# A change to a kernel

A Trainium2 kernel in raw Bass. Each change is traced through the code before it is run; then its result is given, and at the end why.

## The inputs

From the reference program:

~~~python
kernel_name = 'mk_xattn_ffn_d2_seqx_r4_0a30f8'
~~~

The reference program's inputs, by name, type and shape:

~~~text
x: float32 [16, 112, 256]
ctx_1024: float32 [16, 375, 256]
mask_BxS_bk1: bool [16, 112]
L0_xattn_Wq: float32 [256, 1024]
L0_xattn_Wk: float32 [256, 1024]
L0_xattn_Wv: float32 [256, 1024]
L0_xattn_Wo: float32 [1024, 256]
L0_xattn_bo: float32 [256]
L0_ffn_gate_w: float32 [2, 256]
L0_ffn_w1: float32 [2, 256, 1024]
L0_ffn_b1: float32 [2, 1024]
L0_ffn_w2: float32 [2, 1024, 256]
L0_ffn_b2: float32 [2, 256]
L0_ffn_sw1: float32 [256, 1024]
L0_ffn_sb1: float32 [1024]
L0_ffn_sw2: float32 [1024, 256]
L0_ffn_sb2: float32 [256]
L1_ffn_weight_int8: int8 [256, 256]
L1_ffn_weight_scale: float32 [256, 1]
L1_ffn_bias: float32 [256]
~~~

## The kernel

This version passes the check below. Parts that the changes do not touch are left out, as marked.

~~~python
from contextlib import ExitStack
import concourse.bass as bass
from concourse import mybir
F32 = mybir.dt.float32
F32R = mybir.dt.float32r
BF16 = mybir.dt.bfloat16
I8 = mybir.dt.int8
U8 = mybir.dt.uint8
I32 = mybir.dt.int32
ALU = mybir.AluOpType
ACT = mybir.ActivationFunctionType
AX = mybir.AxisListType
P = 128
# ... lines 14 to 20 left out
def split_products(pairs):
    (a_hi, a_lo), (b_hi, b_lo) = pairs
    return ((a_hi, b_hi), (a_hi, b_lo), (a_lo, b_hi))
def positive(value):
    return value > 0 if isinstance(value, int) else True
def build_program(nc, x, ctx_t, ctx_n, row_mask, wq, wk, wv, wo, bo, gate, ffn_up, ffn_b1, ffn_down, ffn_b2,
                  w_int8, w_scale, q_bias, out):
    S, B, D = x.shape
    KT = D // P
    C = ctx_n.shape[1]
    CP = C + C % 2
    JT = 3
    CJ = C // JT
    INNER = wq.shape[2]
    DH = 64
    H = INNER // DH
    HH = H // 2
    PAIRS = HH // 2
    HID = ffn_up.shape[3]
    MT = HID // P
    SCALE = DH ** -0.5
    XSCALE = D ** -0.5
    assert JT * CJ == C and CJ <= P and S <= P and INNER == 2 * 512 and H * S <= 4 * 512
    GB = 4
    NG = B // GB
# ... lines 46 to 52 stand in the diff
        def sem(name):
            return ctx.enter_context(nc.semaphore(name))
        bank = [ctx.enter_context(nc.psum_tensor(f"bank{i}", [P, 512], F32)) for i in range(8)]
        bank_b = [bank[6 + i][:, :].bitcast(BF16) for i in range(2)]
        heads_bank = [bank[6], bank[7]]
        x_all = sb("x_all", [S, B, D])
        ident = sb("ident", [P, P])
        ident_b = sb("ident_b", [P, P], BF16)
        bo_row = sb("bo_row", [S, D])
        xn_t = sb("xn_t", [P, KT, B, S])
        class Norm:
            def __init__(self, name, n):
                self.stats = sb(f"{name}_stats", [S, n, 6])
                self.moments = sb(f"{name}_moments", [S, n, 2])
                self.var = sb(f"{name}_var", [S, n])
# ... lines 68 to 71 left out
                self.step = sem(f"{name}_step")
        norm1, norm2, norm3, norm4 = Norm("norm1", B), Norm("norm2", 1), Norm("norm3", GB), Norm("norm4", B)
        b1_col = sb("b1_col", [P, 3, MT])
        b2_part = sb("b2_part", [P, 3, KT])
        b2_col = sb("b2_col", [P, KT])
        gate_in = sb("gate_in", [P, KT, 2])
        gate_diff = sb("gate_diff", [P, KT])
        gate_rep = sb("gate_rep", [P, KT, P])
        mask_words = sb("mask_words", [S, B // 4], I32)
        mask_u8 = mask_words[:, :].bitcast(U8)
        mask_bias = sb("mask_bias", [S, B])
        neg_max = sb("neg_max", [S, 4])
        row_sum = sb("row_sum", [S, 4])
        row_rcp = sb("row_rcp", [S, 4])
        xn = [sb(f"xn{i}", [S, D])[:, :] for i in range(2)]
# ... lines 87 to 94 stand in the diff
            up_hi[e] = sb(f"up_hi{e}", [P, KT, HID], F32R, stack)
            up_lo[e] = sb(f"up_lo{e}", [P, KT, HID], F32R, stack)
            down_hi[e] = sb(f"down_hi{e}", [P, MT, D], F32R, stack)
            down_lo[e] = sb(f"down_lo{e}", [P, MT, D], F32R, stack)
        ffn_weights(SHARED, ctx)
        with ExitStack() as attn:
            wq_sb = sb("wq_sb", [P, KT, INNER], F32, attn)
            wk_hi, wk_lo = (sb(f"wk_{n}", [P, KT, INNER], F32R, attn) for n in ("hi", "lo"))
            wv_hi, wv_lo = (sb(f"wv_{n}", [P, KT, INNER], F32R, attn) for n in ("hi", "lo"))
            ctx_raw = sb("ctx_raw", [P, KT, CP], F32, attn)
            ctx_hi, ctx_lo = (sb(f"ctx_{n}", [P, KT, CP], F32R, attn) for n in ("hi", "lo"))
            k_stack, q_parts = [None, None], [None, None]
            k_stack[0] = sb("k_stack0", [P, HH, CP], F32R, attn)
            q_parts[0] = sb("q_parts0", [P, 2, 2, PAIRS, S], F32R, attn)
            wo_sb = sb("wo_sb", [P, H // 2, D], F32, attn)
            k_stack[1] = sb("k_stack1", [P, HH, CP], F32R, attn)
            q_parts[1] = sb("q_parts1", [P, 2, 2, PAIRS, S], F32R, attn)
# ... lines 112 to 118 stand in the diff
        ring_t = [r[:, JT * D:JT * D + KT * CP].rearrange("p (k c) -> p k c", k=KT) for r in ring]
        with ExitStack() as ffn:
            xs_hi, xs_lo = ([sb(f"xs_{n}{e}", [P, KT, GT], F32R, ffn) for e in range(3)] for n in ("hi", "lo"))
            not_one = sb("not_one", [P, GT], F32, ffn)
            hid = [sb(f"hid{i}", [P, GT], F32, ffn) for i in range(2)]
            hid_hi, hid_lo = ([sb(f"hid_{n}{i}", [P, GT], F32R, ffn) for i in range(3)] for n in ("hi", "lo"))
            y_t = sb("y_t", [P, KT, GT], F32, ffn)
            xn_more = sb("xn_more", [P, 2 * D], F32, ffn)
            xn += [xn_more[0:S, i * D:(i + 1) * D] for i in range(2)]
            ffn_weights(EXPERT0, ffn)
            ffn_weights(EXPERT1, ffn)
        spare = [r[:, JT * D + KT * CP:] for r in stage]
        energy = [r[0:S, 0:C] for r in spare]
        attn_p = energy
        y_flat = y_t[:, :, :].rearrange("p k n -> p (k n)")
        xq_t = [y_flat[:, i * KT * S:(i + 1) * KT * S].rearrange("p (k s) -> p k s", k=KT) for i in range(2)]
        attn_t = [r[0:CJ, 0:JT * S].rearrange("p (j s) -> p j s", j=JT) for r in (xn_more, y_flat[:, 2 * KT * S:])]
        x_biased = sb("x_biased", [S, B, D])
        ratio = [sb(f"ratio{i}", [S, GB * D]) for i in range(2)]
        xi = [sb(f"xi{i}", [S, GB, D], BF16) for i in range(2)]
        xi_t = [sb(f"xi_t{i}", [P, 2 * GB, S], BF16) for i in range(2)]
        wi = sb("wi", [P, KT, D], BF16)
        abs_row = sb("abs_row", [S, 1])
        abs_all = sb("abs_all", [S, 1])
        x_scale_rcp = sb("x_scale_rcp", [S, 1])
        x_scale = sb("x_scale", [S, 1])
        ratio_scale = sb("ratio_scale", [S, B])
        ratio_shift = sb("ratio_shift", [S, B])
        mean_rstd = sb("mean_rstd", [S, B])
        result = [r[0:S, 0:GB * D] for r in ring]
# ... lines 149 to 154 stand in the diff
        stage_loaded = [sem(f"stage_loaded{i}") for i in range(2)]
        weights_hi = sem("weights_hi")
        weights_split = sem("weights_split")
        ctx_loaded = sem("ctx_loaded")
        ctx_rounded = sem("ctx_rounded")
        ctx_split = sem("ctx_split")
        consts = sem("consts")
        pool_step = sem("pool_step")
        xn_ready = [sem(f"xn_ready{i}") for i in range(3)]
        xn_turned = [sem(f"xn_turned{i}") for i in range(3)]
        xn_t_ready = [sem(f"xn_t_ready{i}") for i in range(3)]
        q_doubled = sem("q_doubled")
        bo_added = sem("bo_added")
        proj_ready = [sem(f"proj_ready{i}") for i in range(2)]
        proj_used = [sem(f"proj_used{i}") for i in range(2)]
        hi_ready = sem("hi_ready")
        scores_ready = sem("scores_ready")
        max_ready = sem("max_ready")
        exp_ready = sem("exp_ready")
        rcp_ready = sem("rcp_ready")
        probs_ready = sem("probs_ready")
        turned_ready = sem("turned_ready")
# ... lines 177 to 182 stand in the diff
        gate_ready = sem("gate_ready")
        not_one_ready = sem("not_one_ready")
        xs_step = sem("xs_step")
        xs_ready = sem("xs_ready")
        up_ready = sem("up_ready")
        relu_ready = sem("relu_ready")
        hid_rounded = sem("hid_rounded")
        hid_ready = sem("hid_ready")
        down_ready = sem("down_ready")
        y_ready = sem("y_ready")
        y_turned = sem("y_turned")
        y_added = sem("y_added")
        ring_n_loaded = [sem(f"ring_n_loaded{i}") for i in range(4)]
        ring_t_loaded = [sem(f"ring_t_loaded{i}") for i in range(4)]
        energy_ready = sem("energy_ready")
# ... lines 198 to 226 left out
        WO_STEP = 4
# ... lines 228 to 240 left out
        def split_unit(first, project, u, c, s):
            if s == 0:
                return None if first and c == 0 else (u, HH - 1, c)
            return (u + 1, s - 1, 1 - c) if project else None
        def halves(b, last):
            return [(0, 2 * b, True, b), (1, 2 * b + 1, not last, b + 1)]
        PIECES = []
        for c in range(2):
            for src, hi, lo in ((wk, wk_hi, wk_lo), (wv, wv_hi, wv_lo)):
                half = slice(512 * c, 512 * c + 512)
                PIECES.append((src[:, :, half], hi[:, :, half], lo[:, :, half],
                               stage[len(PIECES) % 2][:, 1024 * c:1024 * c + 1024]
                               .rearrange("p (a b) -> p a b", a=KT)))
        FFN_PIECE = len(PIECES)
        for e in range(3):
            for src, hi, lo in ((ffn_up[e], up_hi[e], up_lo[e]), (ffn_down[e], down_hi[e], down_lo[e])):
# ... lines 257 to 263 stand in the diff
            def load_piece(i):
                src, _, _, place = PIECES[i]
                if i >= FFN_PIECE:
                    eng.wait_ge(weights_split, i - 1)
                eng.dma_start(place, src).then_inc(half_loaded[i] if i < FFN_PIECE else stage_loaded[i % 2], 16)
            def load_wq(c):
                half = slice(512 * c, 512 * c + 512)
                eng.dma_start(wq_sb[:, :, half], wq[:, :, half]).then_inc(wq_loaded[c], 16)
            eng.dma_start(x_all[:, 0:GB, :], x[:, 0:GB, :]).then_inc(x_loaded[0], 16)
            eng.wait_ge(consts, 1)
            eng.dma_start(ctx_raw[:, :, 0:C], ctx_t[0]).then_inc(ctx_loaded, 16)
            load_piece(0)
            load_wq(0)
            load_piece(1)
            load_piece(2)
            load_wq(1)
            eng.dma_start(bo_row[:, :], bo.rearrange("(a n) -> a n", a=1).broadcast_to([S, D])) \
               .then_inc(bo_loaded, 16)
            load_piece(3)
# ... lines 283 to 285 left out
            eng.dma_start(wo_sb[:, :, :], wo).then_inc(wo_loaded, 16)
# ... lines 287 to 289 left out
                    here, there = slice(DH * e, DH * e + DH), slice(DH - DH * e, 2 * DH - DH * e)
                    eng.dma_start(q_parts[c][there, e].bitcast(F32), q_parts[c][here, e].bitcast(F32)) \
                       .then_inc(q_doubled, 16)
            def batch(b):
                double_q(2 * b + 1, 1)
                double_q(2 * b + 2, 0)
                eng.wait_ge(ctx_split, b + 2)
                eng.dma_start(ctx_raw[:, :, 0:C], ctx_t[b + 2]).then_inc(ctx_loaded, 16)
            double_q(0, 0)
            load_piece(FFN_PIECE)
            load_piece(FFN_PIECE + 1)
            batch(0)
            eng.dma_start(b1_col[:, :, :], ffn_b1).then_inc(small_loaded, 16)
            eng.dma_start(b2_part[:, :, :], ffn_b2).then_inc(small_loaded, 16)
            eng.dma_start(gate_in[:, :, :], gate).then_inc(small_loaded, 16)
# ... lines 305 to 323 stand in the diff
                eng.dma_start(ring_t[r][:, :, 0:C], ctx_t[b]).then_inc(ring_t_loaded[r], 16)
            eng.wait_ge(weights_split, len(PIECES))
            for r in range(4):
                load_ring_t(r, r)
                load_ring_n(r, r)
            with eng.Fori(1, B // 4) as q:
                for r in range(4):
                    eng.wait_ge(energy_ready, 4 * q + r - 3)
                    load_ring_t(4 * q + r, r)
                    eng.wait_ge(mix_ready, 4 * q + r - 3)
                    load_ring_n(4 * q + r, r)
            for i in range(NG):
                for j in range(2):
                    if (i, j) in VECTOR_SUMS:
                        eng.wait_ge(vector_result_ready, VECTOR_SUMS.index((i, j)) + 1)
# ... lines 339 to 341 left out
                    eng.dma_start(out[:, b:b + 2, :], result[i][:, 2 * D * j:2 * D * j + 2 * D]
# ... lines 343 to 345 left out
        def _(eng):
# ... lines 347 to 357 left out
            def batch(b, last=False):
                for c, u, project, _ in halves(b, last):
                    for s in range(HH):
                        g, r = HH * u + s, s % 4
# ... lines 362 to 364 left out
                        eng.tensor_tensor(probs[r][:, :], probs[r][:, :], row_rcp[:, r:r + 1].broadcast_to([S, C]),
# ... lines 366 to 385 left out
            for i in range(NG):
                for j in range(2):
# ... lines 388 to 391 left out
                    half = result[i][:, 2 * D * j:2 * D * j + 2 * D]
# ... lines 393 to 395 left out
        def _(eng):
            def piece_hi(i):
                _, hi, _, place = PIECES[i]
                if i < FFN_PIECE:
                    eng.wait_ge(half_loaded[i], 16)
                else:
                    eng.wait_ge(stage_loaded[i % 2], 16 * ((i - FFN_PIECE) // 2 + 1))
                eng.activation(hi, place, ACT.Copy).then_inc(weights_hi, 1)
            def tokens_out(which, b, psum):
                eng.wait_ge(xn_turned[which], b + 1)
                eng.activation(xn_t[:, :, b, :], psum[:, 0:KT * S].rearrange("p (k s) -> p k s", k=KT), ACT.Copy) \
                   .then_inc(xn_t_ready[which], 1)
            def unit(f, k, cf):
                eng.wait_ge(proj_ready[k % 2], unit_count(f, k))
                if k == Q_UNIT:
                    ps = bank[0][:, 0:PAIRS * S].rearrange("p (a s) -> p a s", a=PAIRS)
                    for e in range(2):
                        rows = slice(DH * e, DH * e + DH)
                        q = eng.activation(q_parts[cf][rows, e, 0], ps[rows], ACT.Copy, scale=SCALE)
                    q.then_inc(hi_ready, 1)
                elif k < V_UNIT:
                    for e in range(2):
                        rows = slice(DH * e, DH * e + DH)
                        o = eng.activation(k_stack[cf][rows, 2 * (k - K_UNIT) + e, :], bank[k % 2][rows, 0:CP],
                                           ACT.Copy)
                    o.then_inc(hi_ready, 1)
                else:
                    eng.activation(v_sb[cf][:, k - V_UNIT, :], bank[k % 2][0:CJ, :], ACT.Copy) \
# ... lines 424 to 430 stand in the diff
                eng.wait_ge(turned_ready, g + 1)
                eng.activation(probs_t[1][:, :, :], bank[5][0:CJ, 0:JT * S].rearrange("p (j s) -> p j s", j=JT),
                               ACT.Copy).then_inc(probs_t_ready[1], 1)
            def batch(b, first=False, last=False):
                for c, u, project, _ in halves(b, last):
                    for s in range(HH):
                        g = HH * u + s
                        r = (HH * c + s) % 4
                        leaving = split_unit(first, project, u, c, s)
                        if leaving:
                            unit(*leaving)
                        if s == NORM_STEP + 1 and c == 0 and not last:
                            tokens_out(0, b + 1, heads_bank[1])
                        if s == NORM_STEP + 1 and c == 1 and not first:
                            tokens_out(1, b - 1, heads_bank[0])
                        if s == 3 and not (first and c == 0):
                            heads_out(u - 1, 1 - c)
                        eng.wait_ge(max_ready, g + 1)
                        eng.activation(probs[r][:, :], bank[2 + s % 2][0:S, 0:C], ACT.Exp,
                                       bias=neg_max[:, r:r + 1], accum_out=row_sum[:, r:r + 1]) \
                           .then_inc(exp_ready, 1)
                        if s % 2 == 1 and not (first and c == 0 and s < 2):
# ... lines 453 to 458 stand in the diff
            tokens_out(0, 0, heads_bank[0])
            piece_hi(1)
            for k in range(4):
                unit(0, k, 0)
            piece_hi(2)
            unit(0, 4, 0)
            piece_hi(3)
            for k in range(V_UNIT, 8):
                unit(0, k, 0)
            batch(0, first=True)
            with eng.Fori(1, B - 1) as b:
                batch(b)
            batch(B - 1, last=True)
            probs_out(B * H - 1)
            heads_out(2 * B - 1, 1)
            def group_out(g):
                for i in range(2):
                    eng.wait_ge(xn_turned[2], 2 * g + i + 1)
                    for j in range(2):
                        o = eng.activation(xn_t[:, :, GB * g + 2 * i + j, :],
                                           bank[6 + i][:, j * KT * S:(j + 1) * KT * S]
                                           .rearrange("p (k s) -> p k s", k=KT), ACT.Copy)
                    o.then_inc(xn_t_ready[2], 1)
            def query(t, j):
                eng.activation(xq_t[j % 2], xn_t[:, :, t, :], ACT.Copy, scale=XSCALE).then_inc(query_ready, 1)
# ... lines 484 to 494 left out
            def attn_out(t, j, tail=False):
                eng.wait_ge(p2_turned, t + 1)
                eng.activation(attn_t[j % 2], attention_banks(j, tail)[1][0:CJ, 0:JT * S]
                               .rearrange("p (j s) -> p j s", j=JT), ACT.Copy).then_inc(p2_t_ready, 1)
            def relus(g, first=False):
                t0 = GB * (g - 1)
                for n in range(STAGES):
# ... lines 502 to 516 left out
                    if first and n in SPLIT_STAGES:
                        piece_hi(EXPERT_PIECE + SPLIT_STAGES.index(n))
                    if first and n == TOKENS_STAGE:
                        tokens_out(1, B - 1, heads_bank[0])
# ... lines 521 to 549 left out
            def ratios(i):
                if i >= 2:
                    eng.wait_ge(clip_ready, i - 1)
                for j in range(GB // 2 if i == 0 else 0, GB):
                    b = GB * i + j
                    o = eng.activation(ratio[i % 2][:, j * D:(j + 1) * D], x_all[:, b, :], ACT.Identity,
                                       scale=ratio_scale[:, b:b + 1], bias=ratio_shift[:, b:b + 1])
                o.then_inc(ratio_ready, 1)
            def xi_out(i):
# ... lines 559 to 561 left out
                eng.activation(xi_t[i % 2][:, :, :], bank_b[i % 2][:, 0:2 * GB * S]
                               .rearrange("p (a s) -> p a s", a=2 * GB), ACT.Copy).then_inc(xi_t_ready, 1)
# ... lines 564 to 570 left out
        def _(eng):
            def piece_lo(i):
                _, hi, lo, place = PIECES[i]
                eng.wait_ge(weights_hi, i + 1)
                eng.tensor_tensor(lo, place, hi.bitcast(F32), ALU.subtract).then_inc(weights_split, 1)
            def split_ctx(b):
                if not (isinstance(b, int) and b == 0):
# ... lines 578 to 580 left out
                eng.tensor_tensor(ctx_lo[:, :, :], ctx_raw[:, :, :], ctx_hi[:, :, :].bitcast(F32), ALU.subtract) \
# ... lines 582 to 615 left out
            def normalise(which, norm, b, j, dest):
                return eng.tensor_scalar(dest, x_all[:, b, :], norm.moments[:, j, 0:1],
                                         norm.rstd[:, bass.ds(j, 1)], ALU.subtract, ALU.mult) \
# ... lines 619 to 624 left out
            def unit_lo(f, k, cf):
                eng.wait_ge(hi_ready, hi_count(f, k))
                if k == Q_UNIT:
                    ps = bank[0][:, 0:PAIRS * S].rearrange("p (a s) -> p a s", a=PAIRS)
                    for e in range(2):
                        rows = slice(DH * e, DH * e + DH)
                        q = eng.scalar_tensor_tensor(out=q_parts[cf][rows, e, 1], in0=ps[rows], scalar=SCALE,
                                                     in1=q_parts[cf][rows, e, 0].bitcast(F32),
                                                     op0=ALU.mult, op1=ALU.subtract)
                    q.then_inc(proj_used[0], 1)
                else:
                    for e in range(2):
                        here, there = slice(DH * e, DH * e + DH), slice(DH - DH * e, 2 * DH - DH * e)
                        h = 2 * (k - K_UNIT) + e
                        o = eng.tensor_tensor(k_stack[cf][there, h, :], bank[k % 2][here, 0:CP],
                                              k_stack[cf][here, h, :].bitcast(F32), ALU.subtract)
                    o.then_inc(proj_used[k % 2], 1)
            def rcp(g, r):
                eng.wait_ge(exp_ready, g + 1)
                eng.reciprocal(row_rcp[:, r:r + 1], row_sum[:, r:r + 1]).then_inc(rcp_ready, 1)
            def probs_out(g):
# ... lines 646 to 651 stand in the diff
                   .then_inc(x_added, 1)
            def split_shared(g):
                src = xn_t[:, :, bass.ds(GB * g, GB), :].rearrange("p k b s -> p k (b s)")
                eng.tensor_copy(xs_hi[SHARED][:, :, :], src).then_inc(xs_step, 1)
                eng.wait_ge(xs_step, 3 * g + 1)
                eng.tensor_tensor(xs_lo[SHARED][:, :, :], src, xs_hi[SHARED][:, :, :].bitcast(F32), ALU.subtract) \
                   .then_inc(xs_ready, 1)
            def choose_experts(g):
                eng.wait_ge(gate_ready, g + 1)
                eng.tensor_scalar(not_one[:, :], (bank[1] if isinstance(g, int) and g == 0 else bank[5])[:, 0:GT], 0.0, None, ALU.is_le).then_inc(not_one_ready, 1)
            def batch(b, first=False, last=False):
                for c, u, project, bf in halves(b, last):
                    for s in range(HH):
                        g = HH * u + s
                        n = HH * c + s
# ... lines 667 to 670 left out
                        eng.wait_ge(scores_ready, g + 1)
                        eng.tensor_reduce(neg_max[:, n % 4:n % 4 + 1], bank[2 + s % 2][0:S, 0:C], AX.X, ALU.max,
                                          negate=True).then_inc(max_ready, 1)
                        leaving = split_unit(first, project, u, c, s)
                        if leaving and leaving[1] < V_UNIT:
                            unit_lo(*leaving)
                        if project and c == 1 and s == 0:
                            eng.wait_ge(proj_ready[1], unit_count(u, 7))
                            split_ctx(b + 1)
                        if s == WO_STEP + 1 and not (first and c == 0):
                            eng.wait_ge(bo_added, b if c == 0 else b + 1)
                            x_update(b - 1 if c == 0 else b, u - 1, 1 - c)
                        if s == WO_STEP and c == 0 and not last:
                            normalise(0, norm1, b + 1, b + 1, xn[0])
                        if first:
# ... lines 686 to 693 stand in the diff
                            split_shared(0)
                        if last and c == 1 and s == 4:
                            choose_experts(0)
                        if s % 2 == 0 and not (first and n < 2):
                            probs_out(g - 2)
            def norm2_waits(b, c, s):
                if (c, s) == (0, WO_STEP + 2):
                    eng.wait_ge(x_added, 2 * b + 2)
                if (c, s) == (0, WO_STEP + 3):
                    eng.wait_ge(norm2.step, (2 + NORM_OPS) * b + 1)
            def norm2_steps(b, c, s):
                base = (2 + NORM_OPS) * b
                if (c, s) == (0, WO_STEP + 2):
                    norm_stats(norm2, 0, b)
                if (c, s) == (0, WO_STEP + 3):
# ... lines 709 to 735 left out
                unit_lo(0, k, 0)
            piece_lo(2)
            norm_batches(norm1, 2 + NORM_OPS, 1, GB - 1)
            batch(0, first=True)
            with eng.Fori(1, B - 1) as b:
                batch(b)
            eng.wait_ge(small_loaded, 16 * SMALL_LOADS)
            eng.tensor_tensor(gate_diff[:, :], gate_in[:, :, 1], gate_in[:, :, 0], ALU.subtract).then_inc(gate_step, 1)
            eng.tensor_tensor(b2_col[:, :], b2_part[:, 0, :], b2_part[:, 1, :], ALU.add).then_inc(gate_step, 1)
            eng.wait_ge(gate_step, 2)
            eng.tensor_tensor(b2_col[:, :], b2_col[:, :], b2_part[:, 2, :], ALU.add).then_inc(gate_step, 1)
            eng.tensor_copy(gate_rep[:, :, :], gate_diff[:, :].rearrange("p (k a) -> p k a", a=1)
                            .broadcast_to([P, KT, P])).then_inc(gate_step, 1)
            eng.tensor_scalar(mask_bias[:, :], mask_u8, 1.0, NEG_BIG, ALU.subtract, ALU.mult).then_inc(mask_ready, 1)
            batch(B - 1, last=True)
# ... lines 751 to 756 stand in the diff
                    x_update(B - 1, 2 * B - 1, 1)
                    eng.wait_ge(x_added, 2 * B)
                    norm_stats(norm2, 0, B - 1)
                    eng.wait_ge(norm2.step, base + 1)
                    norm_moments(norm2, 0)
                if NORM2_STAGE <= n < NORM2_STAGE + 3:
                    i = 5 * (n - NORM2_STAGE)
                    for i in range(i, min(i + 5, NORM_OPS)):
                        norm_op(norm2, base + 2, i, slice(0, 1))
                if n == NORM2_STAGE + 3:
                    eng.wait_ge(norm2.step, base + 2 + NORM_OPS)
                    normalise(1, norm2, B - 1, 0, xn[1])
            def mask_expert0(g):
                eng.wait_ge(not_one_ready, g + 1)
                eng.wait_ge(xs_ready, 3 * g + 1)
# ... lines 772 to 776 left out
            def mask_expert1(g):
                eng.wait_ge(xs_ready, 3 * g + 2)
                for part in (xs_hi, xs_lo):
                    o = eng.tensor_tensor(part[EXPERT1][:, :, :], part[SHARED][:, :, :].bitcast(F32),
                                          part[EXPERT0][:, :, :].bitcast(F32), ALU.subtract)
# ... lines 782 to 789 left out
            def update(t, j, tail=False):
                eng.wait_ge(mix_ready, t + 1)
                eng.wait_ge(rcp2_ready, t + 1)
                eng.scalar_tensor_tensor(out=x_all[:, t, :], in0=attention_banks(j, tail)[2][0:S, 0:D],
# ... lines 794 to 802 left out
            def hidden(g, first=False, last=False):
                t0 = GB * (g - 1)
                for n in range(STAGES):
                    if not first:
                        norm3_waits(g - 1, n)
                        for j in attending(n, 1):
                            largest(t0 + j, j)
                        for j in attending(n, 2):
                            rcp2(t0 + j, j)
                        for j in attending(n, 4):
                            update(t0 + j, j)
                    eng.wait_ge(relu_ready, STAGES * g + n + 1)
                    eng.tensor_copy(hid_hi[n % 3][:, :], hid[n % 2][:, :]).then_inc(hid_rounded, 1)
                    eng.wait_ge(hid_rounded, STAGES * g + n + 1)
                    eng.tensor_tensor(hid_lo[n % 3][:, :], hid[n % 2][:, :], hid_hi[n % 3][:, :].bitcast(F32),
                                      ALU.subtract).then_inc(hid_ready, 1)
                    if first:
# ... lines 820 to 826 stand in the diff
                    if not first:
                        if n == UPDATE_STAGE:
                            y_update(g - 1)
                        norm3_steps(g - 1, n)
                        for j in attending(n, 4):
                            eng.wait_ge(x2_added, t0 + j + 1)
                            last_stats(t0 + j)
                    if n == GATE_STAGE + 1 and not last:
                        choose_experts(g + 1)
                    if n == MT + 2 and not last:
                        split_shared(g + 1)
                    if n == 2 * MT + 2 and not last:
                        mask_expert0(g + 1)
                if first:
                    eng.wait_ge(xn_t_ready[1], B)
                if not last:
# ... lines 843 to 901 left out
            for i in range(NORM_OPS):
# ... lines 903 to 905 left out
                if i == 10:
                    eng.wait_ge(extreme_step, 2 * B)
                    for e in range(2):
                        eng.tensor_tensor(extreme[:, e, :], extreme[:, e, :], norm4.moments[:, :, 0],
                                          ALU.subtract).then_inc(extreme_step, 1)
# ... lines 911 to 928 left out
                   .then_inc(scale_step, 1)
            def ratio_of(b):
                return eng.tensor_scalar(ratio[0][:, b * D:(b + 1) * D], x_all[:, b, :], norm4.moments[:, b, 0:1],
                                         ratio_scale[:, b:b + 1], ALU.subtract, ALU.mult)
            eng.wait_ge(scale_step, 6)
            for b in range(GB // 2):
                ratio_of(b).then_inc(clipped, 1)
            def quantise(i):
                eng.wait_ge(ratio_ready, i + 1)
                eng.wait_ge(clipped, GB // 2 + i)
                eng.tensor_scalar(ratio[i % 2][:, :], ratio[i % 2][:, :], QMAX, -QMAX - 1.0, ALU.min, ALU.max) \
                   .then_inc(clipped, 1)
                eng.wait_ge(clipped, GB // 2 + i + 1)
                if i >= 2:
                    eng.wait_ge(xi_turned, i - 1)
# ... lines 944 to 954 stand in the diff
                        eng.wait_ge(scaled_ready, 2 * i + j + 1)
                        eng.wait_ge(bias_added, 2 * i + j + 1)
                        half = result[i][:, 2 * D * j:2 * D * j + 2 * D]
                        eng.tensor_tensor(half, half, x_biased[:, GB * i + 2 * j:GB * i + 2 * j + 2, :]
                                          .rearrange("s a d -> s (a d)"), ALU.add).then_inc(vector_result_ready, 1)
            for i in range(NG):
                quantise(i)
                if i >= 2:
                    rescale(i - 2)
            rescale(NG - 2)
            rescale(NG - 1)
        @block.tensor
        def _(eng):
            def turn_tokens(which, b, psum):
                eng.wait_ge(xn_ready[which], b + 1)
# ... lines 970 to 972 left out
            def unit(f, k, cf, bf):
                if positive(unit_count(f, k) - 1):
                    eng.wait_ge(proj_used[k % 2], unit_count(f, k) - 1)
                if k == Q_UNIT:
                    if cf == 0:
                        eng.wait_ge(xn_t_ready[0], bf + 1)
                    for p in range(PAIRS):
                        for kt in range(KT):
                            col = (PAIRS * cf + p) * P
                            m = eng.matmul(bank[0][:, p * S:(p + 1) * S], wq_sb[:, kt, col:col + P],
                                           xn_t[:, kt, bf, :], start=(kt == 0), stop=(kt == KT - 1))
                else:
# ... lines 985 to 987 left out
                    for kt in range(KT):
                        if k < V_UNIT:
                            col = (PAIRS * cf + k - K_UNIT) * P
# ... lines 991 to 998 left out
                        for wp, ap in split_products((w, a)):
                            m = eng.matmul(dest, wp, ap, start=(n == 0), stop=(n == 3 * KT - 1))
# ... lines 1001 to 1018 left out
                t.then_inc(turned_ready, 1)
            def mix_values(g, u, c, s, tokens_turned=None):
                if s == 0:
                    for k in range(V_UNIT, 8):
                        eng.wait_ge(proj_used[k % 2], unit_count(u, k))
                    if positive(u - 1):
                        eng.wait_ge(x_added, u - 1)
                    if c == 0 and positive(u - 2):
                        eng.wait_ge(xn_t_ready[1], tokens_turned)
                    if c == 1:
                        eng.wait_ge(xn_t_ready[0], tokens_turned)
                eng.wait_ge(probs_t_ready[s % 2], HH // 2 * u + s // 2 + 1)
                rows = slice(DH * (s % 2), DH * (s % 2) + DH)
                for j in range(JT):
                    m = eng.matmul(heads_bank[c][rows, (s // 2) * S:(s // 2 + 1) * S],
                                   v_sb[c][:, j, s * DH:(s + 1) * DH], probs_t[s % 2][:, j, :],
# ... lines 1035 to 1046 stand in the diff
                    m = eng.matmul((bank[1] if isinstance(g, int) and g == 0 else bank[5])[:, 0:GT], gate_rep[:, k, :],
                                   xn_t[:, k, bass.ds(GB * g, GB), :].rearrange("p b s -> p (b s)"),
                                   start=(k == 0), stop=(k == KT - 1))
                m.then_inc(gate_ready, 1)
            def batch(b, first=False, last=False):
                for c, u, project, bf in halves(b, last):
                    for s in range(HH):
                        g, n = HH * u + s, HH * c + s
                        scores(g, u, c, s)
                        if last and c == 1 and s == 2:
                            eng.wait_ge(gate_step, 4)
                            eng.wait_ge(proj_used[1], unit_count(u, 7))
                            gate_difference(0)
                        if project:
                            if first and c == 0 and s == 0:
                                eng.wait_ge(wq_loaded[1], 16)
                            if first and c == 0 and s == K_UNIT:
                                eng.wait_ge(weights_split, 3)
                            if first and c == 0 and s == V_UNIT:
                                eng.wait_ge(weights_split, 4)
                            unit(u + 1, s, 1 - c, bf)
                        if s == WO_STEP and not (first and c == 0):
# ... lines 1069 to 1071 left out
                        if s == NORM_STEP and c == 0 and not last:
                            turn_tokens(0, b + 1, heads_bank[1])
                        if s == NORM_STEP and c == 1 and not first:
                            turn_tokens(1, b - 1, heads_bank[0])
                        if not (first and n < 2):
                            turn_probs(g - 2, (n - 2) % 4)
                        if not (first and n < 3):
                            back = s < 3
                            turned = (B if last else b + 2) if c == 1 else b - 1
                            mix_values(g - 3, u - 1 if back else u, (1 - c) if back else c, (s - 3) % HH, turned)
            eng.wait_ge(consts, 3)
            turn_tokens(0, 0, heads_bank[0])
            eng.wait_ge(wq_loaded[0], 16)
            unit(0, 0, 0, 0)
            eng.wait_ge(weights_split, 1)
            for k in range(K_UNIT, V_UNIT):
                unit(0, k, 0, 0)
            eng.wait_ge(weights_split, 2)
# ... lines 1090 to 1095 left out
            G = B * H
# ... lines 1097 to 1101 left out
            def turn_y(g):
                if positive(g):
                    eng.wait_ge(x2_added, GB * g)
                for i in range(2):
                    eng.wait_ge(y_ready, KT * g + KT)
                    for j in range(2):
                        for k in range(KT):
                            t = eng.transpose(bank[6 + i][0:S, j * D + k * P:j * D + (k + 1) * P],
                                              y_t[:, k, (2 * i + j) * S:(2 * i + j + 1) * S], ident[:, :])
                    t.then_inc(y_turned, 1)
            def down(g, n):
# ... lines 1113 to 1116 left out
                if isinstance(g, int) and g == 0 and m == 0 and e > 0:
                    eng.wait_ge(weights_split, FFN_PIECE + 2 + 2 * e)
                for k in range(KT):
                    w = [t[e][:, m, k * P:(k + 1) * P] for t in (down_hi, down_lo)]
                    for i, (wp, ap) in enumerate(split_products((w, (hid_hi[n % 3][:, :], hid_lo[n % 3][:, :])))):
                        mm = eng.matmul(bank[3 + k][:, 0:GT], wp, ap, start=(n == 0 and i == 0),
# ... lines 1123 to 1153 left out
            def mix_context(g, j, tail=False):
# ... lines 1155 to 1160 left out
                for i in range(JT):
                    m = eng.matmul(attention_banks(j, tail)[2][0:S, 0:D], attn_t[j % 2][:, i, :],
                                   ring_n[j][:, i, :], start=(i == 0), stop=(i == JT - 1))
                m.then_inc(mix_ready, 1)
            def feed_forward(g, first=False, last=False):
                for n in range(STAGES):
                    e, m = divmod(n, MT)
                    if m == 0:
                        eng.wait_ge(xs_ready, 3 * g + e + 1)
                        if isinstance(g, int) and g == 0:
                            eng.wait_ge(weights_split, FFN_PIECE + 1 + 2 * e)
# ... lines 1172 to 1174 left out
                    for k in range(KT):
                        w = [t[e][:, k, m * P:(m + 1) * P] for t in (up_hi, up_lo)]
                        for wp, ap in split_products((w, (xs_hi[e][:, k, :], xs_lo[e][:, k, :]))):
                            mm = eng.matmul(bank[n % 3][:, 0:GT], wp, ap, start=(i == 0), stop=(i == 3 * KT - 1))
# ... lines 1179 to 1183 left out
                    if first and n == TOKENS_STAGE:
                        turn_tokens(1, B - 1, heads_bank[0])
# ... lines 1186 to 1228 left out
            def products(i):
# ... lines 1230 to 1232 left out
                for h in range(2):
                    if i >= 2:
                        eng.wait_ge(scaled_ready, 2 * (i - 2) + h + 1)
                    for j in range(2):
                        for k in range(KT):
                            m = eng.matmul(bank[2 * (i % 2) + h][0:S, j * D:(j + 1) * D],
# ... lines 1239 to 1246 left out
def kernel(**inputs):
# ... lines 1248 to 1258 left out
    laid = {
# ... lines 1260 to 1276 left out
        "w_scale": np.asarray(inputs["L1_ffn_weight_scale"])[:, 0],
# ... lines 1278 to 1290 left out
~~~

## The check

Each version is built for the chip and then run in the instruction-level simulator with its race detector on. The run must end, and the outputs must be finite and agree with the reference within bounds. A version can fail by a data race, a semaphore race, a deadlock, NaN or inf, wrong values, a read of memory that it has not written, or a refusal by the build. The simulator fills memory that was never written with NaN and refuses most reads of bytes that still belong to an earlier tile.

## Change 1, to the kernel above

~~~diff
--- before.py
+++ after.py
@@ -46,7 +46,7 @@
     GT = GB * S
     STAGES = 3 * MT
     SHARED, EXPERT0, EXPERT1 = 0, 1, 2
-    SMALL_LOADS = 9
+    SMALL_LOADS = 7
     with ExitStack() as ctx:
         def sb(name, shape, dt=F32, stack=ctx):
             return stack.enter_context(nc.sbuf_tensor(name, shape, dt))
@@ -87,8 +87,12 @@
         extreme = sb("extreme", [S, 2, B])
         wi_words = sb("wi_words", [P, KT, D // 4], I32)
         wi_raw = wi_words[:, :, :].rearrange("p k n -> p (k n)").bitcast(I8)
-        ws_row = sb("ws_row", [S, 2, D])
+        with ExitStack() as shared:
+            heads_lo = sb("heads_lo", [P, PAIRS, S], F32R, shared)
+        ws_row = sb("ws_row", [S, 2 * D])[:, :]
         qb_row = sb("qb_row", [S, 2, D])
+        with ExitStack() as shared:
+            wo_hi, wo_lo = (sb(f"wo_{n}", [P, H // 2, D], F32R, shared) for n in ("hi", "lo"))
         stage = [sb(f"stage{i}", [P, 2048]) for i in range(2)]
         up_hi, up_lo, down_hi, down_lo = {}, {}, {}, {}
         def ffn_weights(e, stack):
@@ -112,7 +116,9 @@
             v_sb = [sb(f"v{c}", [CJ, JT, 512], F32, attn) for c in range(2)]
             probs = [sb(f"probs{i}", [S, C], F32, attn) for i in range(4)]
             probs_t = [sb(f"probs_t{i}", [CJ, JT, S], F32, attn) for i in range(2)]
-            heads_t = sb("heads_t", [P, PAIRS, S], F32, attn)
+            with ExitStack() as shared:
+                heads_t = sb("heads_t", [P, PAIRS, S], F32, shared)
+            heads_hi = sb("heads_hi", [P, PAIRS, S], F32R, attn)
         ring_more = [sb(f"ring_more{i}", [P, JT * D + KT * CP]) for i in range(2)]
         ring = [stage[0][:, :], stage[1][:, :], ring_more[0][:, :], ring_more[1][:, :]]
         ring_n = [r[0:CJ, 0:JT * D].rearrange("p (j d) -> p j d", j=JT) for r in ring]
@@ -149,6 +155,7 @@
         x_loaded = [sem(f"x_loaded{i}") for i in range(2)]
         small_loaded = sem("small_loaded")
         bo_loaded = sem("bo_loaded")
+        ws_loaded = sem("ws_loaded")
         wq_loaded = [sem(f"wq_loaded{c}") for c in range(2)]
         wo_loaded = sem("wo_loaded")
         half_loaded = [sem(f"half_loaded{i}") for i in range(4)]
@@ -177,6 +184,9 @@
         probs_t_ready = [sem(f"probs_t_ready{i}") for i in range(2)]
         heads_ready = sem("heads_ready")
         heads_t_ready = sem("heads_t_ready")
+        heads_split = sem("heads_split")
+        wo_rounded = sem("wo_rounded")
+        wo_split = sem("wo_split")
         wo_ready = sem("wo_ready")
         x_added = sem("x_added")
         gate_step = sem("gate_step")
@@ -257,7 +267,7 @@
                 PIECES.append((src, hi[:, :, :], lo[:, :, :], stage[len(PIECES) % 2][:, :]
                                .rearrange("p (a b) -> p a b", a=src.shape[1])))
         EXPERT_PIECE = FFN_PIECE + 2
-        SPLIT_STAGES = (0, 4, 8, 12)
+        SPLIT_STAGES = (4, 6, 10, 12)
         VECTOR_SUMS = [(2, 1), (3, 1)]
         @block.sync
         def _(eng):
@@ -305,19 +315,19 @@
             eng.dma_start(mask_words[:, :], row_mask).then_inc(small_loaded, 16)
             eng.dma_start(wi_words[:, :, :], w_int8).then_inc(small_loaded, 16)
             for j in range(2):
-                eng.dma_start(ws_row[:, j, :], w_scale.rearrange("(a n) -> a n", a=1).broadcast_to([S, D])) \
-                   .then_inc(small_loaded, 16)
                 eng.dma_start(qb_row[:, j, :], q_bias.rearrange("(a n) -> a n", a=1).broadcast_to([S, D])) \
                    .then_inc(small_loaded, 16)
-            for i in range(EXPERT_PIECE, EXPERT_PIECE + 2):
-                load_piece(i)
             with eng.Fori(1, B - 2) as b:
                 batch(b)
             double_q(2 * B - 3, 1)
             double_q(2 * B - 2, 0)
             double_q(2 * B - 1, 1)
-            for i in range(EXPERT_PIECE + 2, len(PIECES)):
+            eng.wait_ge(wo_ready, 2 * B)
+            for i in range(EXPERT_PIECE, len(PIECES)):
                 load_piece(i)
+            for j in range(2):
+                eng.dma_start(ws_row[:, j * D:(j + 1) * D],
+                              w_scale.rearrange("(a n) -> a n", a=1).broadcast_to([S, D])).then_inc(ws_loaded, 16)
             def load_ring_n(b, r):
                 eng.dma_start(ring_n[r], ctx_n[b].rearrange("(j p) d -> p j d", j=JT)).then_inc(ring_n_loaded[r], 16)
             def load_ring_t(b, r):
@@ -424,7 +434,7 @@
                        .then_inc(proj_used[k % 2], 1)
             def heads_out(u, c):
                 eng.wait_ge(heads_ready, HH * (u + 1))
-                eng.activation(heads_t[:, :, :],
+                eng.activation((heads_t if isinstance(u, int) and u == 0 else heads_hi)[:, :, :],
                                heads_bank[c][:, 0:PAIRS * S].rearrange("p (a s) -> p a s", a=PAIRS), ACT.Copy) \
                    .then_inc(heads_t_ready, 1)
             def probs_out(g):
@@ -453,6 +463,10 @@
                             probs_out(g - 2)
                         if first and s == WO_STEP:
                             piece_hi(FFN_PIECE + c)
+                        if first and c == 1 and s == WO_STEP + 2:
+                            eng.wait_ge(weights_split, FFN_PIECE + 2)
+                            eng.wait_ge(wo_loaded, 16)
+                            eng.activation(wo_hi[:, :, :], wo_sb[:, :, :], ACT.Copy).then_inc(wo_rounded, 1)
             eng.wait_ge(ctx_loaded, 16)
             eng.activation(ctx_hi[:, :, :], ctx_raw[:, :, :], ACT.Copy).then_inc(ctx_rounded, 1)
             piece_hi(0)
@@ -646,6 +660,11 @@
                 eng.wait_ge(turned_ready, g + 1)
                 eng.tensor_copy(probs_t[0][:, :, :], bank[4][0:CJ, 0:JT * S].rearrange("p (j s) -> p j s", j=JT)) \
                    .then_inc(probs_t_ready[0], 1)
+            def heads_rest(u, c):
+                eng.wait_ge(heads_t_ready, u + 1)
+                eng.tensor_tensor(heads_lo[:, :, :],
+                                  heads_bank[c][:, 0:PAIRS * S].rearrange("p (a s) -> p a s", a=PAIRS),
+                                  heads_hi[:, :, :].bitcast(F32), ALU.subtract).then_inc(heads_split, 1)
             def x_update(b, u, c):
                 eng.wait_ge(wo_ready, u + 1)
                 eng.tensor_tensor(x_all[:, b, :], x_all[:, b, :], heads_bank[c][0:S, 0:D], ALU.add) \
@@ -686,8 +705,14 @@
                             norm1_steps(n)
                             if n == 3:
                                 piece_lo(3)
+                        if s == 3 and not first:
+                            heads_rest(u - 1, 1 - c)
                         if first and s == WO_STEP + 1:
                             piece_lo(FFN_PIECE + c)
+                        if first and c == 1 and s == WO_STEP + 3:
+                            eng.wait_ge(wo_rounded, 1)
+                            eng.tensor_tensor(wo_lo[:, :, :], wo_sb[:, :, :], wo_hi[:, :, :].bitcast(F32), ALU.subtract) \
+                               .then_inc(wo_split, 1)
                         if not first:
                             norm2_steps(b - 1, c, s)
                         if last and c == 1 and s == 2:
@@ -751,6 +776,7 @@
             G = B * H
             rcp(G - 1, 3)
             probs_out(G - 2)
+            heads_rest(2 * B - 1, 1)
             def finish_attention(n):
                 base = (2 + NORM_OPS) * (B - 1)
                 if n == SUM_STAGE:
@@ -820,7 +846,7 @@
                         finish_attention(n)
                     if first and n == 3:
                         mask_expert0(0)
-                    if first and n == 7:
+                    if first and n == 9:
                         mask_expert1(0)
                     if first and n - 1 in SPLIT_STAGES:
                         piece_lo(EXPERT_PIECE + SPLIT_STAGES.index(n - 1))
@@ -944,11 +970,13 @@
                 eng.tensor_scalar(xi[i % 2][:, :, :].rearrange("s g d -> s (g d)"), ratio[i % 2][:, :],
                                   ROUND_MAGIC, ROUND_MAGIC, ALU.add, ALU.subtract).then_inc(clip_ready, 1)
             def rescale(i):
+                if i == 0:
+                    eng.wait_ge(ws_loaded, 32)
                 for j in range(2):
                     eng.wait_ge(acc_ready, 2 * i + j + 1)
                     eng.scalar_tensor_tensor(out=result[i][:, 2 * D * j:2 * D * j + 2 * D],
                                              in0=bank[2 * (i % 2) + j][0:S, :], scalar=x_scale[:, 0:1],
-                                             in1=ws_row[:, :, :].rearrange("s a d -> s (a d)"),
+                                             in1=ws_row,
                                              op0=ALU.mult, op1=ALU.mult).then_inc(scaled_ready, 1)
                 for j in range(2):
                     if (i, j) in VECTOR_SUMS:
@@ -1035,12 +1063,23 @@
                                    start=(j == 0), stop=(j == JT - 1))
                 m.then_inc(heads_ready, 1)
             def project_out(u, c):
-                eng.wait_ge(heads_t_ready, u + 1)
+                out_bank = heads_bank[c][0:S, 0:D]
                 if isinstance(u, int) and u == 0:
+                    eng.wait_ge(heads_t_ready, 1)
                     eng.wait_ge(wo_loaded, 16)
-                for p in range(PAIRS):
-                    m = eng.matmul(heads_bank[c][0:S, 0:D], heads_t[:, p, :], wo_sb[:, PAIRS * c + p, :],
-                                   start=(p == 0), stop=(p == PAIRS - 1))
+                    for p in range(PAIRS):
+                        m = eng.matmul(out_bank, heads_t[:, p, :], wo_sb[:, PAIRS * c + p, :],
+                                       start=(p == 0), stop=(p == PAIRS - 1))
+                else:
+                    eng.wait_ge(heads_split, u)
+                    eng.wait_ge(wo_split, 1)
+                    n = 0
+                    for p in range(PAIRS):
+                        w = [t[:, p, :] for t in (heads_hi, heads_lo)]
+                        a = [t[:, PAIRS * c + p, :] for t in (wo_hi, wo_lo)]
+                        for wp, ap in split_products((w, a)):
+                            m = eng.matmul(out_bank, wp, ap, start=(n == 0), stop=(n == 3 * PAIRS - 1))
+                            n += 1
                 m.then_inc(wo_ready, 1)
             def gate_difference(g):
                 for k in range(KT):
~~~

### Trace

1. The hunks, in order.
- `SMALL_LOADS` goes from 9 to 7.
- `heads_lo` is allocated and released before `ws_row` (now [S, 2*D]); `wo_hi`, `wo_lo` are allocated and released before `stage`.
- `heads_t` is released before the new `heads_hi`.
- New semaphores: `ws_loaded`, `heads_split`, `wo_rounded`, `wo_split`.
- `SPLIT_STAGES` becomes (4, 6, 10, 12).
- Sync: pieces 6 to 9 and the `ws_row` loads follow a wait on `wo_ready`.
- Scalar: `heads_out` writes `heads_hi` for u > 0; `wo_hi` is rounded in batch 0.
- Vector: `heads_rest`, the `wo_lo` split, `mask_expert1(0)` at n = 9, and the `ws_loaded` wait.
- Tensor: `project_out` uses three float32r products for u > 0.

2. Sizes. Two D-wide pieces fill a 512-column bank, so D = 256 and KT = 2. INNER = 1024 gives H = 16, HH = 8, PAIRS = 4. A stage holds KT*HID = 2048, so HID = 1024, MT = 8, STAGES = 24. S is at most 128.

3. Does any overlay spill onto a neighbour? `heads_lo` takes 4*S*4 = 16S bytes, at most 2048; `ws_row` takes 512*4 = 2048, so `qb_row`, which is loaded early, is not touched. `wo_hi` and `wo_lo` take 8*256*4 = 8192 each, and the two stages are 2048*4 = 8192 each, so they coincide. `heads_t` and `heads_hi` have equal size. `ws_row` keeps its bytes, so later addresses and the attention/FFN overlay do not move. No spill.

4. `SMALL_LOADS`: the remaining loads are b1, b2, gate, mask, wi and two `qb_row`, which is seven. The final wait of 112 is reached and needs all of them.

5. Could `wo_hi` overwrite a stage still in use? Pieces 0 to 5 pass through the stages. Scalar, in batch 0 at c = 1, s = 6, does `eng.wait_ge(weights_split, FFN_PIECE + 2)`, that is 6. All six `piece_lo` reads are then complete, and each followed its `piece_hi`. `wo_sb` has landed by `wait_ge(wo_loaded, 16)`. `wo_lo` waits for `wo_rounded`, which carries both facts to Vector.
Can that wait hang? `piece_hi(5)` runs on Scalar at c = 1, s = 4 and `piece_lo(5)` on Vector at s = 5. Neither needs Scalar to get beyond s = 6, and the wait is met.

6. Heads counting. `heads_rest` is skipped for batch 0, where c = 1 would name u = 0. Batch 1 calls it for u = 1 and 2, a middle batch b for 2b-1 and 2b, and the line after the batches for 2B-1. Thus the count after unit u is u, matching `eng.wait_ge(heads_split, u)`. `heads_t_ready` counts u = 0 as well, so its wait of u+1 is right. The integer test picks `heads_t` only for the literal 0: in the loop u is symbolic, and in the last batch it is a large integer. Writer and reader agree on the name.

7. Is there a hazard on `heads_hi`, `heads_lo` or the bank? Scalar reads the bank, then increments; Vector waits, reads, increments; Tensor waits for `heads_split` before `project_out` writes the same bank. No two engines meet on it. The next `heads_out` waits for `heads_ready` at HH*(u+1), incremented by a matmul issued after the `project_out` of the previous unit. The Trainium skill's TensorE page states that MATMULs start and complete in program order, so those reads of `heads_hi` and `heads_lo` are over; the same chain protects `heads_t` at u = 1. Meanwhile `mix_values` at s = 3 writes `heads_bank[c]`, the other bank.

8. Does the new Vector wait close a cycle? Tensor finishes unit u-1's last mix at s = 2, Scalar's `heads_out` is at s = 3 ahead of its `max_ready` wait, Vector reaches `heads_rest` after its maximum at s = 3, and Tensor needs it at s = 4. At the tail, `rcp(G - 1, 3)` and `probs_out(G - 2)` precede `heads_rest(2 * B - 1, 1)`, so the last mixes have what Vector owes them. No cycle appears.

9. Operands of the new products: `heads_lo` has one PSUM input and one SBUF input. The PSUM page of the Trainium skill allows at most one tensor input from PSUM, which holds. Both matmul operands are F32R, written as F32R by engines; output is [S, 256] fp32 within one bank. The start flag falls on n = 0 and stop on n = 11 = 3*PAIRS - 1. `PAIRS * c + p` matches the index of the fp32 branch. The pairs give hi·hi + hi·lo + lo·hi, with only lo·lo dropped.

10. Sync's moved loads. `wait_ge(wo_ready, 2 * B)`: batches give 1 + 2(B-1) = 2B-1, and the last `project_out` gives 2B. That call stands in lines left out, but `x_update(B - 1, 2 * B - 1, 1)` waits for the same total. After it nothing reads `wo_hi`, `wo_lo` or `heads_lo`, and their writers are behind it through `wo_split` and `heads_split`. So both the pieces and `ws_row` land on dead bytes. Piece 8 still waits for `weights_split` 7, piece 9 for 8.

11. FFN stages: Scalar rounds pieces 6 to 9 at n = 4, 6, 10, 12; Vector splits them at 5, 7, 11, 13. Tensor needs counts 7 and 8 for expert 0 from n = 8, and 9 and 10 for expert 1 from n = 16. Each is produced by an earlier stage. If the last `project_out` stood in a late stage, Scalar would block at n = 4; its place is not printed, so this remains a small doubt.

12. `mask_expert1(0)` at n = 9 still precedes `split_shared(1)` at n = 10, which overwrites its sources and whose `xs_step` and `xs_ready` totals depend on that order. Expert 1 is first used at n = 16.

13. `ws_row`: `rescale(0)` is the first rescale and waits for 32, two loads of 16. Both halves are then present for all later rescales on Vector.

14. Weighed: no step leaves a fault. The riskiest access is the reload of the stages over `wo_hi` and `wo_lo`, closed by `eng.wait_ge(wo_ready, 2 * B)`. The residual risk is the unseen position of the last projection. The forecast is a pass.

Verdict before the run: it passes the check (chance of passing: 86 in 100).

### Result

The version passed the check.

## Why change 1 passed

A near version read memory that it had not written, or went out of bounds:

~~~text
RuntimeError: Attempt to read data for sbuf tensor heads_hi (id: 83) accessed memory that's potentially conflicting with
  - heads_t (line 52, 
~~~

From that version to this one:

~~~diff
--- before.py
+++ after.py
@@ -706,5 +706,5 @@
                             if n == 3:
                                 piece_lo(3)
-                        if s == 3 and not (first and n <= HH):
+                        if s == 3 and not first:
                             heads_rest(u - 1, 1 - c)
                         if first and s == WO_STEP + 1:
~~~

The easiest place to break is unit 0. `heads_out` writes `(heads_t if isinstance(u, int) and u == 0 else heads_hi)`, and the allocation gives `heads_t` and `heads_hi` the same bytes, because `heads_t` is released first. `heads_rest` always reads `heads_hi`. For unit 0 those bytes hold `heads_t`, so it must not run there. The line `if s == 3 and not first:` skips batch 0 whole; unit 0 then goes through the fp32 branch, which reads `heads_t`.

The near version had `not (first and n <= HH)`. With `n = HH * c + s` and HH = 8, batch 0 reaches s = 3 at n = 3, which is skipped, and at n = 11, which is not. There u = 1, so `heads_rest(0, 0)` waited for `heads_t_ready` at 1 and read `heads_hi`. The message names exactly that: a read of `heads_hi` that conflicts with `heads_t`.

By the code, the extra call would also put `heads_split` one ahead of `eng.wait_ge(heads_split, u)`, so Tensor could read `heads_lo` before the matching write (not run). The deciding rule comes from the check: most reads of bytes that still belong to an earlier tile are refused, and this read of `heads_hi` was one of them.

On a chip. No chip run of this version is shown, and a pass in the simulator leaves that open.

The trace in hindsight. The forecast was right. Step 6 decided it: "skipped for batch 0, where c = 1 would name u = 0", together with its finding that writer and reader agree on the name. Step 3 had already set `heads_t` and `heads_hi` on equal space. The recount agrees: batch 1 calls `heads_rest` for units 1 and 2, and the total after unit u is u. Steps 10 and 11 rested on lines left out for the place of the last `project_out`; the pass settles, for the simulator, that the run ends and that the wait for `2 * B` is met.

To carry over. When one unit of a loop is written under another tensor name on shared bytes, check that every reader of the new name skips exactly that unit, by evaluating the guard at the unit's real index, and that every count it raises agrees with its waits.
